# A change to a kernel

A Trainium2 kernel in Tile for eight cores. Each change is traced through the code before it is run; then its result is given, and at the end why.

## The inputs

From the reference program:

~~~python
kernel_name = 'mk_macaron_d1_jaxref_r4_8cde1e'
~~~

The reference program's inputs, by name, type and shape, before any split over the cores:

~~~text
L0_attn_x: bfloat16 [2, 2048, 256]
L0_attn_in_proj_w: bfloat16 [1024, 256]
L0_attn_conv_w: bfloat16 [512, 4]
L0_attn_conv_b: bfloat16 [512]
L0_attn_x_proj_w: bfloat16 [96, 512]
L0_attn_dt_proj_w: bfloat16 [512, 64]
L0_attn_dt_proj_b: bfloat16 [512]
L0_attn_A_log: bfloat16 [512, 16]
L0_attn_D: bfloat16 [512]
L0_attn_out_proj_w: bfloat16 [256, 512]
L0_attn_c_fc_w: bfloat16 [512, 256]
L0_attn_c_proj_w: bfloat16 [256, 512]
L0_ffn_gate_w: bfloat16 [8, 256]
L0_ffn_gate_b: bfloat16 [8]
L0_ffn_W1: bfloat16 [8, 256, 1024]
L0_ffn_b1: bfloat16 [8, 1024]
L0_ffn_W2: bfloat16 [8, 1024, 256]
L0_ffn_b2: bfloat16 [8, 256]
~~~

## The kernel

This version passes the check below. Parts that the changes do not touch are left out, as marked.

~~~python
from contextlib import ExitStack, contextmanager
import concourse.bass as bass
import concourse.tile as tile
from concourse import mybir
from concourse.kernels.custom_comms.mesh import (
    tile_mesh_allgather_device,
    tile_mesh_alltoall_device,
    tile_mesh_reducescatter_device,
)
BF = mybir.dt.bfloat16
F32 = mybir.dt.float32
U32 = mybir.dt.uint32
# ... lines 13 to 16 left out
G8 = [list(range(8))]
CAP = 640
NH = 10
RMS_EPS = 1.1920928955078125e-07
def input_shard_spec():
# ... lines 22 to 39 stand in the diff
        self.tc, self.nc, self.ins, self.out = tc, tc.nc, ins, outs[0]
        self.cst = es.enter_context(tc.sbuf_pool(name="cst", bufs=1))
        self.keep = es.enter_context(tc.sbuf_pool(name="keep", bufs=1))
        self.st = es.enter_context(tc.sbuf_pool(name="st", bufs=3))
        self.dr = es.enter_context(tc.tile_pool(name="dr", bufs=1, space=bass.MemoryType.DRAM))
        self.pa = es.enter_context(tc.psum_pool(name="pa", bufs=4))
        self.pb = es.enter_context(tc.psum_pool(name="pb", bufs=4))
        self.nt = 0
    def ps(self, shape, dt=F32, pool=None):
        self.nt += 1
        if pool is None:
            return self.pa.tile(shape, dt, name=f"psa{self.nt}", tag="a")
        return pool.tile(shape, dt, name=f"psb{self.nt}", tag="b")
    def setup(self):
        nc, ins, c = self.nc, self.ins, self.cst
        self.pid = nc.partition_id()
# ... lines 56 to 62 stand in the diff
        nc.scalar.dma_start(out=self.gbb[:], in_=ins["L0_ffn_gate_b"][:].unsqueeze(0))
        self.W1 = c.tile([128, 2, 1024], BF, name="W1")
        nc.sync.dma_start(out=self.W1[:], in_=ins["L0_ffn_W1"][0].rearrange("(k p) f -> p k f", p=128))
        self.W2 = c.tile([128, 8, 256], BF, name="W2")
        nc.sync.dma_start(out=self.W2[:], in_=ins["L0_ffn_W2"][0].rearrange("(k p) d -> p k d", p=128))
        self.b1b = c.tile([8, 128], BF, name="b1b")
        nc.scalar.dma_start(out=self.b1b[:], in_=ins["L0_ffn_b1"][0].rearrange("(k p) -> k p", p=128))
        self.b2 = c.tile([1, 256], BF, name="b2")
        nc.scalar.dma_start(out=self.b2[:], in_=ins["L0_ffn_b2"][:, :])
        self.idf = c.tile([128, 128], F32, name="idf")
        nc.gpsimd.memset(self.idf[:], 1.0)
        nc.gpsimd.affine_select(out=self.idf[:], in_=self.idf[:], pattern=[[-1, 128]], compare_op=ALU.is_equal,
                                fill=0.0, base=0, channel_multiplier=1)
        self.idb = c.tile([128, 128], BF, name="idb")
        nc.vector.tensor_copy(self.idb[:], self.idf[:])
# ... lines 78 to 85 left out
        nc.gpsimd.affine_select(out=self.U[:], in_=self.ones[:], pattern=[[1, 128]], compare_op=ALU.is_ge,
                                fill=0.0, base=0, channel_multiplier=-1)
        io = c.tile([128, 128], I32, name="io_i")
        nc.gpsimd.iota(io[:], pattern=[[1, 128]], base=0, channel_multiplier=0)
        self.iof = c.tile([128, 128], F32, name="iof")
        nc.vector.tensor_copy(self.iof[:], io[:])
        iop = c.tile([128, 1], I32, name="iop_i")
        nc.gpsimd.iota(iop[:], pattern=[[0, 1]], base=0, channel_multiplier=1)
        self.iop = c.tile([128, 1], F32, name="iop")
        nc.vector.tensor_copy(self.iop[:], iop[:])
        self.ecol = c.tile([128, 1], F32, name="ecol")
        nc.vector.tensor_copy(self.ecol[:], self.iof[:, bass.ds(self.pid, 1)])
        self.h128 = c.tile([128, NH], F32, name="h128")
# ... lines 99 to 104 stand in the diff
        for i in range(2):
            d = self.dr.tile([4096, 256], BF, name=f"part{i}")
            self.part.append(d)
        gwf = c.tile([8, 256], F32, name="gwf")
        nc.vector.tensor_copy(gwf[:], self.gw[:])
        self.gwT = c.tile([128, 2, 8], F32, name="gwT")
        p = self.ps([128, 2, 8])
        for k in range(2):
            nc.tensor.transpose(p[:, k, :], gwf[:, k * 128:(k + 1) * 128], self.idf[0:8, 0:8])
# ... lines 114 to 118 left out
        p = self.ps([128, 8])
        nc.tensor.transpose(p[:], b1f[:], self.idf[0:8, 0:8])
        self.b1 = c.tile([128, 8], F32, name="b1")
        nc.vector.tensor_copy(self.b1[:], p[:])
    def tr(self, dst, srcs, ev):
        nc = self.nc
        n, w = len(srcs), srcs[0].shape[0]
        rows = srcs[0].shape[1]
        p = self.ps([rows, n, w], BF)
        for i, s in enumerate(srcs):
            nc.tensor.transpose(p[:, i, :], s, self.idb[0:w, 0:w])
        if ev == "v":
            nc.vector.tensor_copy(dst, p[:])
        else:
            nc.scalar.copy(dst, p[:])
# ... lines 134 to 151 stand in the diff
        wo = c.tile([128, 2, 512], BF, name="wo")
        ld.dma_start(out=wo[:], in_=ins["L0_attn_out_proj_w"].rearrange("(k p) e -> p k e", p=128))
        cf = c.tile([128, 4, 256], BF, name="cf")
# ... lines 155 to 192 stand in the diff
                inst.ins, o.ins.name,
                mybir.DependencyInfo(mybir.DependencyClass.Sync, mybir.DependencyReason.DATA),
                reason="start order")
    def zero_part(self, li, *others):
        dv = self.part[li][:, :].rearrange("(p r) d -> p (r d)", p=128)
        self.zeroed[li] = [self.nc.sync.dma_start(out=dv[:, j * 2048:(j + 1) * 2048], in_=self.zero[:])
                           for j in range(4)]
        for d in self.zeroed[li]:
# ... lines 201 to 209 stand in the diff
    def rsqrt(self, out, v, e):
        nc = self.nc
        nc.scalar.activation(out[:], v, AF.Ln, bias=self.eps[:, e:e + 1])
# ... lines 213 to 245 stand in the diff
        old = {k: getattr(self, k, None) for k in pools}
        with ExitStack() as es:
            for k, n in pools.items():
                setattr(self, k, es.enter_context(self.tc.sbuf_pool(name=f"{name}_{k}", bufs=n, reuse_waits="tile")))
            yield
        for k, v in old.items():
            setattr(self, k, v)
    def moe(self, x, li, out):
        with self.scope(f"moe{li}", wk=1, rot=3):
            self.moe_body(x, li, out)
    def moe_body(self, x, li, out):
        nc, tc, wk, rot = self.nc, self.tc, self.wk, self.rot
# ... lines 258 to 281 left out
        nc.vector.tensor_tensor(ex[:], srt[:], srt[:, :, 0:1].to_broadcast([128, 4, 8]), ALU.subtract)
        nc.scalar.activation(ex[:], ex[:], AF.Exp)
        z = wk.tile([128, 4, 1], F32, name=f"z{li}", tag="z")
        nc.vector.reduce_sum(z[:], ex[:], axis=AX.X)
        nc.vector.reciprocal(z[:], z[:])
# ... lines 287 to 304 stand in the diff
        if li == 0:
            self.zero_part(0, self.gate_i)
        cs = self.ps([128, 64])
        nc.tensor.matmul(cs[:], self.U[:], Mv, start=True, stop=True)
        tot = self.ps([128, 64])
# ... lines 310 to 312 left out
        inc = wk.tile([128, 2, 32], F32, name=f"inc{li}", tag="inc")
        for c in range(2):
            nc.vector.tensor_tensor_scan(inc[:, c, :], tots[:, c, :], tots[:, c, :], 0.0, ALU.add, ALU.bypass)
        pos = wk.tile([128, 2, 32], F32, name=f"pos{li}", tag="pos")
        nc.vector.tensor_tensor(inc[:], inc[:], tots[:], ALU.subtract)
        nc.vector.scalar_tensor_tensor(pos[:].rearrange("p c g -> p (c g)"), cs[:], -1.0,
                                       inc[:].rearrange("p c g -> p (c g)"), ALU.add, ALU.add)
        keep = wk.tile([128, 2, 32], F32, name=f"keep{li}", tag="keep")
        nc.vector.scalar_tensor_tensor(keep[:], pos[:], float(CAP), M[:], ALU.is_lt, ALU.mult)
        sl = wk.tile([128, 2, 32], F32, name=f"sl{li}", tag="sl")
        for c in range(2):
            nc.vector.scalar_tensor_tensor(sl[:, c, :], pos[:, c, :], float(1 + c * CAP), keep[:, c, :],
                                           ALU.add, ALU.mult)
# ... lines 326 to 332 stand in the diff
        nc.vector.memset(ge[:, :, NH:NH + 1], 0.0)
        nc.vector.tensor_tensor(ge[:, :, 0:NH], slot[:].unsqueeze(2).to_broadcast([128, 32, NH]),
                                self.h128[:].unsqueeze(1).to_broadcast([128, 32, NH]), ALU.is_ge)
        oh = wk.tile([128, 32, NH], F32, name=f"oh{li}", tag="oh")
        nc.vector.tensor_tensor(oh[:], ge[:, :, 0:NH], ge[:, :, 1:NH + 1], ALU.subtract)
        nh = wk.tile([128, 32], F32, name=f"nh{li}", tag="nh")
        nc.vector.reduce_sum(nh[:], ge[:, :, 1:NH], axis=AX.X)
        lo = wk.tile([128, 32], F32, name=f"lo{li}", tag="lo")
# ... lines 341 to 347 stand in the diff
        for s in range(4):
            nc.vector.tensor_tensor(ohl[:, s * 8:(s + 1) * 8, :],
                                    lo[:, s * 8:(s + 1) * 8].unsqueeze(2).to_broadcast([128, 8, 128]),
                                    self.iof[:].unsqueeze(1).to_broadcast([128, 8, 128]), ALU.is_equal)
        inv = self.ps([128, 3, NH])
        for g in range(32):
            nc.tensor.matmul(inv[:].rearrange("p a b -> p (a b)"), ohl[:, g, :],
                             R[:, g].rearrange("p a b -> p (a b)"), start=(g == 0), stop=(g == 31))
        sv = wk.tile([128, 3, NH], F32, name=f"sv{li}", tag="sv")
        nc.vector.tensor_copy(sv[:], inv[:])
        tokf = wk.tile([128, NH], F32, name=f"tokf{li}", tag="tokf")
        nc.vector.scalar_tensor_tensor(tokf[:], sv[:, 1, :], 128.0, sv[:, 0, :], ALU.mult, ALU.add)
        gi = wk.tile([128, NH], U32, name=f"gi{li}", tag="gi")
        nc.vector.tensor_scalar(gi[:], tokf[:], -128.0, 0.0, ALU.add, ALU.max)
        emp = wk.tile([128, NH], F32, name=f"emp{li}", tag="emp")
        nc.vector.tensor_scalar(emp[:], tokf[:], 128.0, 16384.0, ALU.is_lt, ALU.mult)
        si = wk.tile([128, NH], U32, name=f"si{li}", tag="si")
# ... lines 365 to 367 left out
        for ch in range(NH // 2):
# ... lines 369 to 389 left out
            for s in range(2):
# ... lines 391 to 398 left out
                sc = nc.gpsimd.indirect_dma_start(out=part[:, :],
# ... lines 400 to 407 left out
        with tc.collective(replica_groups=G8, shared_outs=[r[:] for r in rcv], sems=2) as cc:
            inc = []
            for i in range(2):
                inc.append(cc.remote_dma_broadcast_einops(rcv[i][:], pv[:, 2 * i:2 * i + 2], remote_sem=cc.sems[i],
                                                          rearrange="R S k p d -> S p R k d"))
                self.after(cc.last_trigger, *scat)
            for i in range(2):
                cc.wait_inc(cc.sems[i], inc[i], acquire=[rcv[i][:]])
        for i in range(2):
            p = self.ps([128, 512], pool=self.pb)
            for r in range(8):
                nc.tensor.matmul(p[:], self.idb[:], rcv[i][:, r].rearrange("p k d -> p (k d)"),
                                 start=(r == 0), stop=(r == 7))
            nc.vector.scalar_tensor_tensor(out[:, 2 * i:2 * i + 2, :].rearrange("p k d -> p (k d)"), p[:], 0.5,
# ... lines 422 to 602 stand in the diff
        self.setup()
        x1 = self.keep.tile([128, 4, 256], F32, name="x1")
        self.moe(self.xin, 0, x1)
# ... lines 606 to 620 stand in the diff
~~~

## The check

Each version is built for the chip and then run in the instruction-level simulator with its race detector on. The run must end, and the outputs must be finite and agree with the reference within bounds. A version can fail by a data race, a semaphore race, a deadlock, NaN or inf, wrong values, a read of memory that it has not written, or a refusal by the build. The simulator fills memory that was never written with NaN and refuses most reads of bytes that still belong to an earlier tile. Tile gives a tile its slot at its first write; tiles of one tag take their slots in the order in which the code first writes them, while other ready work may be reordered; a deadlock over slots is found when the kernel is built.

## Change 1, to the kernel above

~~~diff
--- before.py
+++ after.py
@@ -22,18 +22,14 @@
     q = ("core_b", "hbm")
     a = ("core_a", "core_b", "hbm")
     return {
-        "L0_attn_x": ("core_a", q, None),
+        "L0_attn_x": ("core_a", None, None),
         "L0_ffn_W1": (a, None, None),
         "L0_ffn_b1": (a, None),
         "L0_ffn_W2": (a, None, None),
         "L0_ffn_b2": (a, None),
-        "L0_attn_conv_w": (q, None),
-        "L0_attn_conv_b": (q,),
-        "L0_attn_x_proj_w": (None, q),
         "L0_attn_dt_proj_w": (q, None),
         "L0_attn_dt_proj_b": (q,),
         "L0_attn_A_log": (q, None),
-        "L0_attn_D": (q,),
     }
 class K:
     def __init__(self, tc, ins, outs, es):
@@ -56,7 +52,10 @@
         self.b4 = (self.pid // 4) * 4
         self.q = self.pid % 4
         self.xin = c.tile([128, 4, 256], BF, name="xin")
-        nc.sync.dma_start(out=self.xin[:], in_=ins["L0_attn_x"][0].rearrange("(k p) d -> p k d", p=128))
+        for h in range(2):
+            nc.sync.dma_start(out=self.xin[:, 2 * h:2 * h + 2, :],
+                              in_=ins["L0_attn_x"][0, bass.ds(self.q * 256 + h * 1024, 256), :]
+                              .rearrange("(k p) d -> p k d", p=128))
         self.gw = c.tile([8, 256], BF, name="gw")
         nc.scalar.dma_start(out=self.gw[:], in_=ins["L0_ffn_gate_w"][:, :])
         self.gbb = c.tile([1, 8], BF, name="gbb")
@@ -99,6 +98,11 @@
         nc.vector.tensor_scalar(self.h128[:], self.iof[:, 0:NH], 128.0, None, ALU.mult)
         self.m32 = c.tile([128, 32], F32, name="m32")
         nc.vector.reduce_sum(self.m32[:], self.idf[:].rearrange("p (j t) -> p t j", j=4), axis=AX.X)
+        self.blk = c.tile([128, 32], F32, name="blk")
+        for b in range(2):
+            nc.vector.tensor_copy(
+                self.blk[:, b * 16:(b + 1) * 16].rearrange("p (h q k) -> p h q k", h=2, k=2),
+                self.iof[:, b * 16 + 1:b * 16 + 17].rearrange("p (q h k) -> p h q k", h=2, k=2))
         self.zero = c.tile([128, 2048], BF, name="zero")
         nc.vector.memset(self.zero[:], 0.0)
         self.part, self.zeroed = [], {}
@@ -134,18 +138,17 @@
     def setup_mamba(self):
         nc, ins, c = self.nc, self.ins, self.cst
         ld = nc.sync
-        winx = c.tile([128, 256], BF, name="winx")
-        ld.dma_start(out=winx[:], in_=ins["L0_attn_in_proj_w"][bass.ds(self.q * 128, 128), :])
-        winz = c.tile([128, 256], BF, name="winz")
-        ld.dma_start(out=winz[:], in_=ins["L0_attn_in_proj_w"][bass.ds(self.q * 128 + 512, 128), :])
-        small = c.tile([128, 4 + 1 + 1 + 16 + 1], BF, name="small")
+        win = c.tile([128, 8, 256], BF, name="win")
+        ld.dma_start(out=win[:], in_=ins["L0_attn_in_proj_w"].rearrange("(k p) d -> p k d", p=128))
+        small = c.tile([128, 4, 6], BF, name="small")
+        own = c.tile([128, 17], BF, name="own")
         with nc.allow_non_contiguous_dma("small vectors"):
-            ld.dma_start(out=small[:, 0:4], in_=ins["L0_attn_conv_w"][:, :])
-            ld.dma_start(out=small[:, 4:5], in_=ins["L0_attn_conv_b"][:].unsqueeze(1))
-            ld.dma_start(out=small[:, 5:6], in_=ins["L0_attn_dt_proj_b"][:].unsqueeze(1))
-            ld.dma_start(out=small[:, 6:22], in_=ins["L0_attn_A_log"][:, :])
-            ld.dma_start(out=small[:, 22:23], in_=ins["L0_attn_D"][:].unsqueeze(1))
-        xpw = c.tile([96, 128], BF, name="xpw")
+            ld.dma_start(out=small[:, :, 0:4], in_=ins["L0_attn_conv_w"].rearrange("(k p) c -> p k c", p=128))
+            ld.dma_start(out=small[:, :, 4:5], in_=ins["L0_attn_conv_b"].rearrange("(k p o) -> p k o", p=128, o=1))
+            ld.dma_start(out=small[:, :, 5:6], in_=ins["L0_attn_D"].rearrange("(k p o) -> p k o", p=128, o=1))
+            ld.dma_start(out=own[:, 0:16], in_=ins["L0_attn_A_log"][:, :])
+            ld.dma_start(out=own[:, 16:17], in_=ins["L0_attn_dt_proj_b"][:].unsqueeze(1))
+        xpw = c.tile([96, 512], BF, name="xpw")
         ld.dma_start(out=xpw[:], in_=ins["L0_attn_x_proj_w"][:, :])
         dtw = c.tile([128, 64], BF, name="dtw")
         ld.dma_start(out=dtw[:], in_=ins["L0_attn_dt_proj_w"][:, :])
@@ -155,38 +158,41 @@
         ld.dma_start(out=cf[:], in_=ins["L0_attn_c_fc_w"].rearrange("(k p) d -> p k d", p=128))
         cp = c.tile([128, 2, 512], BF, name="cp")
         ld.dma_start(out=cp[:], in_=ins["L0_attn_c_proj_w"].rearrange("(k p) e -> p k e", p=128))
-        sm = c.tile([128, 23], F32, name="sm")
-        nc.vector.tensor_copy(sm[:], small[:])
-        self.conv_b, self.dt_b = sm[:, 4:5], sm[:, 5:6]
+        self.sm = c.tile([128, 4, 6], F32, name="sm")
+        nc.vector.tensor_copy(self.sm[:], small[:])
+        so = c.tile([128, 17], F32, name="so")
+        nc.vector.tensor_copy(so[:], own[:])
+        self.dt_b = so[:, 16:17]
         self.A = c.tile([128, 16], F32, name="A")
-        nc.scalar.activation(self.A[:], sm[:, 6:22], AF.Exp)
+        nc.scalar.activation(self.A[:], so[:, 0:16], AF.Exp)
         nc.vector.tensor_scalar(self.A[:], self.A[:], -1.0, None, ALU.mult)
-        self.diagD = c.tile([128, 128], BF, name="diagD")
-        nc.vector.tensor_scalar(self.diagD[:], self.idf[:], sm[:, 22:23], None, ALU.mult)
-        wk4 = c.tile([128, 4, 256], BF, name="wk4")
-        for k in range(4):
-            nc.vector.tensor_scalar(wk4[:, k, :], winx[:], sm[:, k:k + 1], None, ALU.mult)
-        self.WkT = c.tile([128, 4, 2, 128], BF, name="WkT")
-        for k in range(4):
-            self.tr(self.WkT[:, k], [wk4[:, k, 0:128], wk4[:, k, 128:256]], "v")
-        self.WzT = c.tile([128, 2, 128], BF, name="WzT")
-        self.tr(self.WzT[:], [winz[:, 0:128], winz[:, 128:256]], "v")
-        self.xpT = c.tile([128, 1, 96], BF, name="xpT")
-        self.tr(self.xpT[:], [xpw[:]], "v")
+        self.WkT = c.tile([128, 4, 4, 2, 128], BF, name="WkT")
+        for m in range(4):
+            wk4 = c.tile([128, 4, 256], BF, name=f"wk4_{m}", tag=f"wk4_{m % 2}")
+            for k in range(4):
+                nc.vector.tensor_scalar(wk4[:, k, :], win[:, m, :], self.sm[:, m, k:k + 1], None, ALU.mult)
+            self.tr(self.WkT[:, m].rearrange("p a b c -> p (a b) c"),
+                    [wk4[:, k, h * 128:(h + 1) * 128] for k in range(4) for h in range(2)], "s" if m % 2 else "v")
+        self.WzT = c.tile([128, 4, 2, 128], BF, name="WzT")
+        self.tr(self.WzT[:].rearrange("p a b c -> p (a b) c"),
+                [win[:, 4 + m, h * 128:(h + 1) * 128] for m in range(4) for h in range(2)], "s")
+        self.xpT = c.tile([128, 4, 96], BF, name="xpT")
+        p = self.ps([128, 4, 96], BF)
+        for m in range(4):
+            nc.tensor.transpose(p[:, m, :], xpw[:, m * 128:(m + 1) * 128], self.idb[0:96, 0:96])
+        for lo, hi, to in ((0, 64, 0), (80, 96, 64), (64, 80, 80)):
+            nc.vector.tensor_copy(self.xpT[:, :, to:to + hi - lo], p[:, :, lo:hi])
         self.dtT = c.tile([64, 1, 128], BF, name="dtT")
         self.tr(self.dtT[:], [dtw[:]], "v")
         self.woT = c.tile([128, 4, 256], BF, name="woT")
         self.cfT = c.tile([128, 2, 512], BF, name="cfT")
         self.cpT = c.tile([128, 4, 256], BF, name="cpT")
-        for j in range(4):
-            self.tr(self.woT[:, j].rearrange("p (a b) -> p a b", a=2),
-                    [wo[:, k, j * 128:(j + 1) * 128] for k in range(2)], "s")
-            self.tr(self.cpT[:, j].rearrange("p (a b) -> p a b", a=2),
-                    [cp[:, k, j * 128:(j + 1) * 128] for k in range(2)], "s")
-        for k in range(2):
-            self.tr(self.cfT[:, k].rearrange("p (a b) -> p a b", a=4),
-                    [cf[:, j, k * 128:(k + 1) * 128] for j in range(4)], "s")
-        self.sel = self.idb[0:96, 64:96]
+        self.tr(self.woT[:].rearrange("p j (a b) -> p (j a) b", a=2),
+                [wo[:, k, j * 128:(j + 1) * 128] for j in range(4) for k in range(2)], "s")
+        self.tr(self.cpT[:].rearrange("p j (a b) -> p (j a) b", a=2),
+                [cp[:, k, j * 128:(j + 1) * 128] for j in range(4) for k in range(2)], "v")
+        self.tr(self.cfT[:].rearrange("p k (a b) -> p (k a) b", a=4),
+                [cf[:, j, k * 128:(k + 1) * 128] for k in range(2) for j in range(4)], "s")
     def after(self, inst, *others):
         for o in others:
             self.tc.add_manual_dep(
@@ -201,9 +207,10 @@
             self.after(d, *others)
     def stats(self, x, name):
         nc = self.nc
-        st = self.st.tile([128, 4, 6], F32, name=f"{name}_st", tag="bnst")
-        mv = self.st.tile([128, 4, 2], F32, name=f"{name}_mv", tag="bnmv")
-        for k in range(4):
+        n = x.shape[1]
+        st = self.st.tile([128, n, 6], F32, name=f"{name}_st", tag=f"bnst{n}")
+        mv = self.st.tile([128, n, 2], F32, name=f"{name}_mv", tag=f"bnmv{n}")
+        for k in range(n):
             nc.vector.bn_stats(st[:, k, :], x[:, k, :])
             nc.vector.bn_aggr(mv[:, k, :], st[:, k, :])
         return mv
@@ -213,33 +220,35 @@
         nc.scalar.activation(out[:], out[:], AF.Exp, scale=-0.5)
     def layernorm(self, out, x, name, out2=None, rms2=False):
         nc = self.nc
+        n = x.shape[1]
         mv = self.stats(x, name)
-        rs = self.st.tile([128, 4, 1], F32, name=f"{name}_rs", tag="rs")
+        rs = self.st.tile([128, n, 1], F32, name=f"{name}_rs", tag=f"rs{n}")
         self.rsqrt(rs, mv[:, :, 1:2], 0)
         if out2 is not None:
             r2 = rs
             if rms2:
-                ms = self.st.tile([128, 4, 1], F32, name=f"{name}_ms", tag="ms")
+                ms = self.st.tile([128, n, 1], F32, name=f"{name}_ms", tag=f"ms{n}")
                 nc.vector.tensor_tensor(ms[:], rs[:], rs[:], ALU.mult)
                 nc.vector.tensor_tensor(ms[:], ms[:], mv[:, :, 1:2], ALU.mult)
-                r2 = self.st.tile([128, 4, 1], F32, name=f"{name}_r2", tag="r2")
+                r2 = self.st.tile([128, n, 1], F32, name=f"{name}_r2", tag=f"r2{n}")
                 self.rsqrt(r2, ms[:], 1)
                 nc.vector.tensor_tensor(r2[:], r2[:], rs[:], ALU.mult)
-            nm = self.st.tile([128, 4, 1], F32, name=f"{name}_nm", tag="nm")
+            nm = self.st.tile([128, n, 1], F32, name=f"{name}_nm", tag=f"nm{n}")
             nc.vector.scalar_tensor_tensor(nm[:], mv[:, :, 0:1], -1.0, r2[:], ALU.mult, ALU.mult)
-            for k in range(4):
+            for k in range(n):
                 nc.scalar.activation(out2[:, k, :], x[:, k, :], AF.Identity, bias=nm[:, k, :], scale=r2[:, k, :])
-        for k in range(4):
+        for k in range(n):
             nc.vector.tensor_scalar(out[:, k, :], x[:, k, :], mv[:, k, 0:1], rs[:, k, :], ALU.subtract, ALU.mult)
     def rmsnorm(self, out, x, name):
         nc = self.nc
+        n = x.shape[1]
         mv = self.stats(x, name)
-        ms = self.st.tile([128, 4, 1], F32, name=f"{name}_ms", tag="ms")
+        ms = self.st.tile([128, n, 1], F32, name=f"{name}_ms", tag=f"ms{n}")
         nc.vector.tensor_tensor(ms[:], mv[:, :, 0:1], mv[:, :, 0:1], ALU.mult)
         nc.vector.tensor_tensor(ms[:], ms[:], mv[:, :, 1:2], ALU.add)
-        rs = self.st.tile([128, 4, 1], F32, name=f"{name}_rs", tag="rs")
+        rs = self.st.tile([128, n, 1], F32, name=f"{name}_rs", tag=f"rs{n}")
         self.rsqrt(rs, ms[:], 1)
-        for k in range(4):
+        for k in range(n):
             nc.vector.tensor_scalar(out[:, k, :], x[:, k, :], rs[:, k, :], None, ALU.mult)
     @contextmanager
     def scope(self, name, **pools):
@@ -287,18 +296,20 @@
         rt = wk.tile([128, 4, 4], F32, name=f"rt{li}", tag="rt")
         nc.vector.tensor_copy(rt[:, :, 0:2], idx[:, :, 0:2])
         rt_i = nc.vector.tensor_tensor(rt[:, :, 2:4], ex[:, :, 0:2], z[:].to_broadcast([128, 4, 2]), ALU.mult)
-        ra = wk.tile([128, 8, 16], F32, name=f"ra{li}", tag="ra")
+        ra = wk.tile([128, 2, 8, 8], F32, name=f"ra{li}", tag="ra")
         with tc.collective(replica_groups=G8, shared_outs=[ra[:], xd[:, :]], sems=2) as cc:
-            n0 = cc.remote_dma_broadcast_einops(ra[:], rt[:].rearrange("p a b -> p (a b)"), remote_sem=cc.sems[0],
-                                                repeat="R p c -> S p R c")
+            n0 = cc.remote_dma_broadcast_einops(ra[:], rt[:].rearrange("p (h k) c -> p h (k c)", h=2),
+                                                remote_sem=cc.sems[0], repeat="R p h c -> S p h R c")
             n1 = cc.remote_dma_broadcast_einops(xd[:, :], xnb[:], remote_sem=cc.sems[1],
                                                 repeat="R p k d -> S (R k p) d")
             cc.wait_inc(cc.sems[0], n0, acquire=[ra[:]])
             cc.wait_inc(cc.sems[1], n1, acquire=[xd[:, :]])
-        rav = ra[:].rearrange("p r (k c) -> p (r k) c", c=4)
+        rav = ra[:].rearrange("p h (b q) (k c) -> p b h (q k) c", b=2, c=4)
+        def by_token(t):
+            return t.rearrange("p (b h g) -> p b h g", b=2, h=2)
         M = wk.tile([128, 2, 32], BF, name=f"M{li}", tag="M")
         for c in range(2):
-            m_i = nc.vector.tensor_scalar(M[:, c, :], rav[:, :, c], self.ecol[:], None, ALU.is_equal)
+            m_i = nc.vector.tensor_scalar(by_token(M[:, c, :]), rav[:, :, :, :, c], self.ecol[:], None, ALU.is_equal)
             if c == 0:
                 self.gate_i = m_i
         Mv = M[:].rearrange("p c g -> p (c g)")
@@ -326,7 +337,8 @@
         slot = wk.tile([128, 32], F32, name=f"slot{li}", tag="slot")
         nc.vector.scalar_tensor_tensor(slot[:], sl[:, 0, :], -1.0, sl[:, 1, :], ALU.add, ALU.add)
         pr = wk.tile([128, 2, 32], F32, name=f"pr{li}", tag="pr")
-        nc.vector.tensor_tensor(pr[:], rav[:, :, 2:4].rearrange("p g c -> p c g"), keep[:], ALU.mult)
+        for c in range(2):
+            nc.vector.tensor_tensor(by_token(pr[:, c, :]), rav[:, :, :, :, 2 + c], by_token(keep[:, c, :]), ALU.mult)
         prob = wk.tile([128, 32], F32, name=f"prob{li}", tag="prob")
         nc.vector.tensor_tensor(prob[:], pr[:, 0, :], pr[:, 1, :], ALU.add)
         ge = wk.tile([128, 32, NH + 1], F32, name=f"ge{li}", tag="ge")
@@ -341,7 +353,7 @@
         nc.vector.scalar_tensor_tensor(lo[:], nh[:], -128.0, slot[:], ALU.mult, ALU.add)
         R = wk.tile([128, 32, 3, NH], BF, name=f"R{li}", tag="R")
         nc.gpsimd.tensor_scalar(R[:, :, 0, :], oh[:], self.iop[:], None, ALU.mult)
-        nc.gpsimd.tensor_tensor(R[:, :, 1, :], oh[:], self.iof[:, 1:33].unsqueeze(2).to_broadcast([128, 32, NH]),
+        nc.gpsimd.tensor_tensor(R[:, :, 1, :], oh[:], self.blk[:].unsqueeze(2).to_broadcast([128, 32, NH]),
                                 ALU.mult)
         nc.gpsimd.tensor_tensor(R[:, :, 2, :], oh[:], prob[:].unsqueeze(2).to_broadcast([128, 32, NH]), ALU.mult)
         ohl = wk.tile([128, 32, 128], BF, name=f"ohl{li}", tag="ohl")
@@ -422,181 +434,191 @@
                                            x[:, 2 * i:2 * i + 2, :].rearrange("p k d -> p (k d)"),
                                            ALU.mult, ALU.add)
     def mamba(self, x1, x2):
-        with self.scope("mb", wk=1):
+        nc = self.nc
+        with self.scope("mb", wk=1, rot=3, rot2=2):
             wk = self.wk
-            self.u = wk.tile([128, 2048], BF, name="u")
-            self.zs = wk.tile([128, 2048], BF, name="zs")
+            self.xh = wk.tile([128, 2, 2, 259], BF, name="xh")
+            self.hal = wk.tile([128, 2, 9, 6], BF, name="hal")
+            nc.vector.memset(self.hal[:, :, 0, :], 0.0)
             self.dt = wk.tile([128, 2048], F32, name="dt")
             self.BT = wk.tile([128, 2, 8, 16], F32, name="BT")
             self.dtuT = wk.tile([128, 2, 8, 128], BF, name="dtuT")
-            self.cd = [self.dr.tile([16, 1024], BF, name=f"cd{i}") for i in range(2)]
-            with self.scope("mbf", wk=1, rot=3):
-                self.mamba_front(x1, x2)
-            with self.scope("mbs", wk=1, rot=3, rot2=2):
-                self.mamba_scan()
-                self.mamba_back(x2)
-    def mamba_front(self, x1, x2):
-        nc, tc, wk, rot = self.nc, self.tc, self.wk, self.rot
-        u, zs, dt = self.u, self.zs, self.dt
-        base = self.b4 * 512
-        xm = wk.tile([128, 4, 256], BF, name="xm")
-        self.layernorm(x2, x1, "xm", out2=xm, rms2=True)
-        xmT = wk.tile([128, 2, 512], BF, name="xmT")
+            self.us = [wk.tile([128, 8, 256], BF, name=f"us{h}") for h in range(2)]
+            self.zs = [wk.tile([128, 4, 256], BF, name=f"zs{h}") for h in range(2)]
+            self.ur = [wk.tile([128, 8, 256], BF, name=f"ur{h}") for h in range(2)]
+            self.dl = [wk.tile([64, 8, 256], BF, name=f"dl{h}") for h in range(2)]
+            self.Ba = [wk.tile([128, 8, 32], F32, name=f"Ba{h}") for h in range(2)]
+            self.cd = [self.dr.tile([8, 16, 256], BF, name=f"cd{h}") for h in range(2)]
+            self.hl = wk.tile([128, 16], BF, name="hl")
+            for h in range(2):
+                self.project(h, x1, x2)
+            nc.scalar.preload_act_table_set("natural_log_exp_and_others")
+            self.steps(0)
+            self.scan(0)
+            self.steps(1)
+            self.back(0, x1, x2)
+            self.scan(1)
+            self.back(1, x1, x2)
+    def project(self, h, x1, x2):
+        nc, tc, wk = self.nc, self.tc, self.wk
+        sl = slice(2 * h, 2 * h + 2)
+        xh, us = self.xh, self.us[h]
+        xm = wk.tile([128, 2, 256], BF, name=f"xm{h}")
+        self.layernorm(x2[:, sl], x1[:, sl], f"xm{h}", out2=xm, rms2=True)
+        p = self.ps([128, 2, 2, 128], BF)
         for k in range(2):
-            self.tr(xmT[:, k].rearrange("p (a b) -> p a b", a=4),
-                    [xm[:, t, k * 128:(k + 1) * 128] for t in range(4)], "s" if k else "v")
-        ev = wk.tile([128, 2, 8, 512], BF, name="ev")
-        tile_mesh_allgather_device(tc, ev[:], xmT[:], "R p k t -> S p k R t", replica_groups=G8)
-        evf = ev[:].rearrange("p k r t -> p k (r t)")
-        xdp = [wk.tile([96, 1024], BF, name=f"xdp{i}") for i in range(2)]
-        xda = [wk.tile([96, 8, 1024], BF, name=f"xda{i}") for i in range(2)]
-        for tb in range(4):
-            cols = slice(tb * 512, (tb + 1) * 512)
-            p = self.ps([128, 512])
-            first = True
-            for k in (3, 2, 1, 0):
-                sh = 3 - k
-                c0 = sh if tb == 0 else 0
-                for kb in range(2):
-                    nc.tensor.matmul(p[:, c0:512], self.WkT[:, k, kb, :],
-                                     evf[:, kb, bass.ds(base + (tb * 512 + c0 - sh), 512 - c0)],
-                                     start=first, stop=(k == 0 and kb == 1))
-                    first = False
-            i_u = nc.scalar.activation(u[:, cols], p[:], AF.Silu, bias=self.conv_b)
-            p = self.ps([96, 512])
-            nc.tensor.matmul(p[:], self.xpT[:, 0, :], u[:, cols], start=True, stop=True)
-            nc.vector.tensor_copy(xdp[tb // 2][:, (tb % 2) * 512:(tb % 2 + 1) * 512], p[:])
-        self.zero_part(1, i_u)
-        for tb in range(4):
-            p = self.ps([128, 512])
-            for kb in range(2):
-                nc.tensor.matmul(p[:], self.WzT[:, kb, :], evf[:, kb, bass.ds(base + tb * 512, 512)],
-                                 start=(kb == 0), stop=(kb == 1))
-            nc.scalar.activation(zs[:, tb * 512:(tb + 1) * 512], p[:], AF.Silu)
-        with tc.collective(replica_groups=G8, shared_outs=[x[:] for x in xda], sems=2) as cc:
-            inc = [cc.remote_dma_broadcast_einops(xda[i][:], xdp[i][:], remote_sem=cc.sems[i],
-                                                  repeat="R p t -> S p R t") for i in range(2)]
-            for i in range(2):
-                cc.wait_inc(cc.sems[i], inc[i], acquire=[xda[i][:]])
-        nc.scalar.preload_act_table_set("natural_log_exp_and_others")
-        b1k = self.b4 * 1024
-        for hf in range(2):
-            xf = xda[hf][:].rearrange("p r t -> p (r t)")
-            for t2 in range(2):
-                sl = slice(hf * 1024 + t2 * 512, hf * 1024 + (t2 + 1) * 512)
-                p = self.ps([128, 512])
-                for j in range(4):
-                    nc.tensor.matmul(p[:], self.dtT[:, 0, :], xf[0:64, bass.ds(b1k + (j * 1024 + t2 * 512), 512)],
-                                     start=(j == 0), stop=(j == 3))
-                m = rot.tile([128, 512], F32, name=f"spm{hf}{t2}", tag="spm")
-                nc.vector.tensor_scalar(m[:], p[:], self.dt_b, 30.0, ALU.add, ALU.min)
-                nc.scalar.activation(m[:], m[:], AF.Exp)
-                nc.scalar.activation(m[:], m[:], AF.Ln, bias=1.0)
-                nc.vector.scalar_tensor_tensor(dt[:, sl], p[:], self.dt_b, m[:], ALU.add, ALU.max)
-                dtu = rot.tile([128, 512], BF, name=f"dtu{hf}{t2}", tag="dtu")
-                nc.vector.tensor_tensor(dtu[:], dt[:, sl], u[:, sl], ALU.mult)
-                self.tr(self.dtuT[:, hf, t2 * 4:(t2 + 1) * 4, :], [dtu[:, c * 128:(c + 1) * 128] for c in range(4)], "s")
-            p = self.ps([128, 8, 16])
-            for c in range(8):
-                for j in range(4):
-                    nc.tensor.matmul(p[:, c, :], xf[:, bass.ds(b1k + (j * 1024 + c * 128), 128)],
-                                     self.idb[0:96, 64:80], start=(j == 0), stop=(j == 3))
-            nc.vector.tensor_copy(self.BT[:, hf], p[:])
-            cr = rot.tile([16, 1024], BF, name=f"cr{hf}", tag="cr")
-            for t2 in range(2):
-                p = self.ps([16, 512])
-                for j in range(4):
-                    nc.tensor.matmul(p[:], self.idb[0:96, 80:96],
-                                     xf[:, bass.ds(b1k + (j * 1024 + t2 * 512), 512)],
-                                     start=(j == 0), stop=(j == 3))
-                nc.vector.tensor_copy(cr[:, t2 * 512:(t2 + 1) * 512], p[:])
-            nc.sync.dma_start(out=self.cd[hf][:, :], in_=cr[:])
-    def mamba_scan(self):
-        nc, tc, wk, rot, rot2 = self.nc, self.tc, self.wk, self.rot, self.rot2
-        u, zs, dt = self.u, self.zs, self.dt
-        hl = wk.tile([128, 16], BF, name="hl")
-        ys = self.ys = wk.tile([128, 8, 512], BF, name="ys")
-        n = 0
-        for hf in range(2):
-            t0 = hf * 1024
-            yp = [self.ps([128, 512], pool=self.pb) for _ in range(2)]
-            for t2 in range(2):
-                nc.tensor.matmul(yp[t2][:], self.diagD[:], u[:, t0 + t2 * 512:t0 + (t2 + 1) * 512],
-                                 start=True, stop=False)
-            for sg in range(4):
-                Cb = rot2.tile([128, 4, 1024], BF, name=f"Cb{hf}{sg}", tag="Cb")
-                nc.sync.dma_start(out=Cb[:], in_=self.cd[hf][4 * sg:4 * sg + 4, :].unsqueeze(0)
-                                  .to_broadcast([128, 4, 1024]))
-                D = rot2.tile([128, 8, 4, 32], BF, name=f"D{hf}{sg}", tag="D")
-                (nc.vector if hf + sg == 0 else nc.gpsimd).tensor_tensor(
-                    D[:], self.m32[:].unsqueeze(1).unsqueeze(1).to_broadcast([128, 8, 4, 32]),
-                    self.BT[:, hf, :, 4 * sg:4 * sg + 4].unsqueeze(3).to_broadcast([128, 8, 4, 32]), ALU.mult)
-                dB = rot2.tile([128, 4, 8, 4, 32], BF, name=f"dB{hf}{sg}", tag="dB")
-                for cq in range(2):
-                    for j in range(4):
-                        p = self.ps([128, 4, 4, 32])
-                        for c in range(4):
-                            nc.tensor.matmul(p[:, c], self.dtuT[32 * j:32 * j + 32, hf, cq * 4 + c, :],
-                                             D[32 * j:32 * j + 32, cq * 4 + c, :, :], start=True, stop=True,
-                                             tile_position=(32 * j, 0))
-                        nc.scalar.copy(dB[:, :, cq * 4:cq * 4 + 4, j, :], p[:].rearrange("p c s t -> p s c t"))
-                H = rot2.tile([128, 4, 1024], BF, name=f"H{hf}{sg}", tag="H")
-                for si in range(4):
-                    s = sg * 4 + si
-                    dA = rot.tile([128, 1024], F32, name=f"dA{hf}_{s}", tag="dA")
-                    nc.scalar.activation(dA[:], dt[:, t0:t0 + 1024], AF.Exp, scale=self.A[:, s:s + 1])
-                    nc.vector.tensor_tensor_scan(H[:, si, :], dA[:],
-                                                 dB[:, si].rearrange("p c j t -> p (c j t)"),
-                                                 hl[:, s:s + 1] if hf else 0.0, ALU.mult, ALU.add)
-                    g = rot.tile([128, 1024], BF, name=f"g{hf}_{s}", tag="g")
-                    (nc.vector if s % 8 == 7 else nc.gpsimd).tensor_tensor(g[:], H[:, si, :], Cb[:, si, :], ALU.mult)
-                    for t2 in range(2):
-                        nc.tensor.matmul(yp[t2][:], self.idb[:], g[:, t2 * 512:(t2 + 1) * 512],
-                                         start=False, stop=(s == 15))
-                if hf == 0:
-                    nc.scalar.copy(hl[:, 4 * sg:4 * sg + 4], H[:, :, 1023])
-            for t2 in range(2):
-                tb = hf * 2 + t2
-                nc.vector.tensor_tensor(ys[:, tb, :], yp[t2][:], zs[:, tb * 512:(tb + 1) * 512], ALU.mult)
-                nc.vector.tensor_copy(ys[:, 4 + tb, :], ys[:, tb, :])
-    def mamba_back(self, x2):
-        nc, tc, wk = self.nc, self.tc, self.wk
-        base = self.b4 * 512
-        yr = wk.tile([128, 8, 512], BF, name="yr")
-        tile_mesh_alltoall_device(tc, yr[:], self.ys[:], replica_groups=G8)
-        yrf = yr[:].rearrange("p r t -> p (r t)")
-        for t in range(4):
+            for t in range(2):
+                nc.tensor.transpose(p[:, k, t, :], xm[:, t, k * 128:(k + 1) * 128], self.idb[:])
+        nc.vector.tensor_copy(xh[:, :, h, 3:259], p[:].rearrange("p k t c -> p k (t c)"))
+        hs = wk.tile([128, 6], BF, name=f"hs{h}")
+        nc.vector.tensor_copy(hs[:].rearrange("p (k c) -> p k c", k=2), xh[:, :, h, 256:259])
+        ha = wk.tile([128, 8, 6], BF, name=f"ha{h}")
+        tile_mesh_allgather_device(tc, ha[:], hs[:], "R p c -> S p R c", replica_groups=G8)
+        nc.vector.tensor_copy(self.hal[:, :, 4 * h + 1:4 * h + 5, :], ha[:].rearrange("p (b q) c -> p b q c", b=2))
+        hv = self.hal[:].rearrange("p b n c -> p (b n) c")
+        nc.vector.tensor_copy(xh[:, :, h, 0:3].unsqueeze(1),
+                              hv[:, bass.ds((self.pid // 4) * 9 + (self.q + 4 * h), 1), :]
+                              .rearrange("p o (k c) -> p o k c", k=2))
+        for m2 in range(2):
+            p = self.ps([128, 2, 256])
+            for m in range(2):
+                for k in range(2):
+                    nc.tensor.matmul(p[:, m, :], self.WzT[:, 2 * m2 + m, k, :], xh[:, k, h, 3:259],
+                                     start=(k == 0), stop=(k == 1))
+            nc.scalar.activation(self.zs[h][:, 2 * m2:2 * m2 + 2, :], p[:], AF.Silu)
+        for m in range(4):
             p = self.ps([128, 256])
             for j in range(4):
-                nc.tensor.matmul(p[:], yrf[:, bass.ds(base + (j * 512 + t * 128), 128)], self.woT[:, j, :],
-                                 start=(j == 0), stop=(j == 3))
-            nc.vector.tensor_tensor(x2[:, t, :], x2[:, t, :], p[:], ALU.add)
-    def mlp(self, x3):
-        with self.scope("mlp", wk=1, rot=3):
-            self.mlp_body(x3)
-    def mlp_body(self, x3):
+                for k in range(2):
+                    nc.tensor.matmul(p[:], self.WkT[:, m, j, k, :], xh[:, k, h, j:j + 256],
+                                     start=(j == 0 and k == 0), stop=(j == 3 and k == 1))
+            nc.scalar.activation(us[:, m, :], p[:], AF.Silu, bias=self.sm[:, m, 4:5])
+            nc.vector.tensor_copy(us[:, 4 + m, :], us[:, m, :])
+        p = self.ps([80, 256])
+        for m in range(4):
+            nc.tensor.matmul(p[:], self.xpT[:, m, 0:80], us[:, m, :], start=(m == 0), stop=(m == 3))
+        xl = wk.tile([80, 256], BF, name=f"xl{h}")
+        nc.vector.tensor_copy(xl[:], p[:])
+        p = self.ps([128, 2, 16])
+        for t in range(2):
+            for m in range(4):
+                nc.tensor.matmul(p[:, t, :], us[:, m, t * 128:(t + 1) * 128], self.xpT[:, m, 80:96],
+                                 start=(m == 0), stop=(m == 3))
+        bt = wk.tile([128, 32], F32, name=f"bt{h}")
+        nc.vector.tensor_copy(bt[:], p[:].rearrange("p t s -> p (t s)"))
+        ur, dl, Ba, cd = self.ur[h], self.dl[h], self.Ba[h], self.cd[h]
+        with tc.collective(replica_groups=G8, shared_outs=[ur[:], dl[:], Ba[:], cd[:, :, :]], sems=4) as cc:
+            n = [cc.remote_dma_broadcast_einops(ur[:], us[:], remote_sem=cc.sems[0], rearrange="R p S t -> S p R t"),
+                 cc.remote_dma_broadcast_einops(dl[:], xl[0:64, :], remote_sem=cc.sems[1], repeat="R p t -> S p R t"),
+                 cc.remote_dma_broadcast_einops(Ba[:], bt[:], remote_sem=cc.sems[2], repeat="R p t -> S p R t"),
+                 cc.remote_dma_broadcast_einops(cd[:, :, :], xl[64:80, :], remote_sem=cc.sems[3],
+                                                repeat="R p t -> S R p t")]
+            for i, o in ((1, dl[:]), (0, ur[:]), (2, Ba[:]), (3, cd[:, :, :])):
+                cc.wait_inc(cc.sems[i], n[i], acquire=[o])
+    def steps(self, h):
+        nc, rot = self.nc, self.rot
+        b1k = self.b4 * 256
+        dlf = self.dl[h][:].rearrange("p r t -> p (r t)")
+        urf = self.ur[h][:].rearrange("p r t -> p (r t)")
+        nc.vector.tensor_copy(self.BT[:, h].rearrange("p (r k) s -> p r (k s)", r=4),
+                              self.Ba[h][:, bass.ds(self.b4, 4), :])
+        for t2 in range(2):
+            sl = slice(h * 1024 + t2 * 512, h * 1024 + (t2 + 1) * 512)
+            p = self.ps([128, 512])
+            nc.tensor.matmul(p[:], self.dtT[:, 0, :], dlf[:, bass.ds(b1k + t2 * 512, 512)], start=True, stop=True)
+            m = rot.tile([128, 512], F32, name=f"spm{h}{t2}", tag="spm")
+            nc.vector.tensor_scalar(m[:], p[:], self.dt_b, 30.0, ALU.add, ALU.min)
+            nc.scalar.activation(m[:], m[:], AF.Exp)
+            nc.scalar.activation(m[:], m[:], AF.Ln, bias=1.0)
+            nc.vector.scalar_tensor_tensor(self.dt[:, sl], p[:], self.dt_b, m[:], ALU.add, ALU.max)
+            dtu = rot.tile([128, 512], BF, name=f"dtu{h}{t2}", tag="dtu")
+            nc.vector.tensor_tensor(dtu[:], self.dt[:, sl], urf[:, bass.ds(b1k + t2 * 512, 512)], ALU.mult)
+            self.tr(self.dtuT[:, h, t2 * 4:(t2 + 1) * 4, :], [dtu[:, c * 128:(c + 1) * 128] for c in range(4)], "s")
+    def scan(self, h):
+        nc, tc, wk, rot, rot2 = self.nc, self.tc, self.wk, self.rot, self.rot2
+        t0 = h * 1024
+        yp = [self.ps([128, 512], pool=self.pb) for _ in range(2)]
+        for sg in range(4):
+            Cb = rot2.tile([128, 4, 1024], BF, name=f"Cb{h}{sg}", tag="Cb")
+            for s in range(4):
+                nc.sync.dma_start(out=Cb[:, s].rearrange("p (r t) -> p r t", r=4),
+                                  in_=self.cd[h][bass.ds(self.b4, 4), 4 * sg + s, :].unsqueeze(0)
+                                  .to_broadcast([128, 4, 256]))
+            D = rot2.tile([128, 8, 4, 32], BF, name=f"D{h}{sg}", tag="D")
+            (nc.vector if h + sg == 0 else nc.gpsimd).tensor_tensor(
+                D[:], self.m32[:].unsqueeze(1).unsqueeze(1).to_broadcast([128, 8, 4, 32]),
+                self.BT[:, h, :, 4 * sg:4 * sg + 4].unsqueeze(3).to_broadcast([128, 8, 4, 32]), ALU.mult)
+            dB = rot2.tile([128, 4, 8, 4, 32], BF, name=f"dB{h}{sg}", tag="dB")
+            for cq in range(2):
+                for j in range(4):
+                    p = self.ps([128, 4, 4, 32])
+                    for c in range(4):
+                        nc.tensor.matmul(p[:, c], self.dtuT[32 * j:32 * j + 32, h, cq * 4 + c, :],
+                                         D[32 * j:32 * j + 32, cq * 4 + c, :, :], start=True, stop=True,
+                                         tile_position=(32 * j, 0))
+                    nc.scalar.copy(dB[:, :, cq * 4:cq * 4 + 4, j, :], p[:].rearrange("p c s t -> p s c t"))
+            H = rot2.tile([128, 4, 1024], BF, name=f"H{h}{sg}", tag="H")
+            for si in range(4):
+                s = sg * 4 + si
+                dA = rot.tile([128, 1024], F32, name=f"dA{h}_{s}", tag="dA")
+                nc.scalar.activation(dA[:], self.dt[:, t0:t0 + 1024], AF.Exp, scale=self.A[:, s:s + 1])
+                sc = nc.vector.tensor_tensor_scan(H[:, si, :], dA[:], dB[:, si].rearrange("p c j t -> p (c j t)"),
+                                                  self.hl[:, s:s + 1] if h else 0.0, ALU.mult, ALU.add)
+                if h == 0 and s == 4:
+                    self.zero_part(1, sc)
+                g = rot.tile([128, 1024], BF, name=f"g{h}_{s}", tag="g")
+                (nc.vector if s % 8 == 7 else nc.gpsimd).tensor_tensor(g[:], H[:, si, :], Cb[:, si, :], ALU.mult)
+                for t2 in range(2):
+                    nc.tensor.matmul(yp[t2][:], self.idb[:], g[:, t2 * 512:(t2 + 1) * 512],
+                                     start=(s == 0), stop=(s == 15))
+            if h == 0:
+                nc.scalar.copy(self.hl[:, 4 * sg:4 * sg + 4], H[:, :, 1023])
+        ys = wk.tile([128, 8, 256], BF, name=f"ys{h}")
+        yr = wk.tile([128, 8, 256], BF, name=f"yr{h}")
+        for t2 in range(2):
+            for d in range(2):
+                nc.scalar.copy(ys[:, 4 * d + 2 * t2:4 * d + 2 * t2 + 2, :].rearrange("p r t -> p (r t)"), yp[t2][:])
+        tile_mesh_alltoall_device(tc, yr[:], ys[:], replica_groups=G8)
+        self.yr = yr
+    def back(self, h, x1, x2):
         nc, wk, rot = self.nc, self.wk, self.rot
-        hn = wk.tile([128, 4, 256], BF, name="hn")
-        self.rmsnorm(hn, x3, "hn")
-        hT = wk.tile([128, 2, 512], BF, name="hT")
+        sl = slice(2 * h, 2 * h + 2)
+        yg = wk.tile([128, 4, 256], BF, name=f"yg{h}")
+        for m in range(4):
+            nc.vector.scalar_tensor_tensor(yg[:, m:m + 1, :], self.us[h][:, m:m + 1, :], self.sm[:, m, 5:6],
+                                           self.yr[:, bass.ds(self.b4 + m, 1), :], ALU.mult, ALU.add)
+        nc.vector.tensor_tensor(yg[:], yg[:], self.zs[h][:], ALU.mult)
+        p = self.ps([128, 2, 256])
+        for t in range(2):
+            for m in range(4):
+                nc.tensor.matmul(p[:, t, :], yg[:, m, t * 128:(t + 1) * 128], self.woT[:, m, :],
+                                 start=(m == 0), stop=(m == 3))
+        nc.vector.tensor_tensor(x2[:, sl, :], x2[:, sl, :], p[:], ALU.add)
+        hn = wk.tile([128, 2, 256], BF, name=f"hn{h}")
+        self.rmsnorm(hn, x2[:, sl], f"hn{h}")
+        hT = wk.tile([128, 2, 256], BF, name=f"hT{h}")
+        p = self.ps([128, 2, 2, 128], BF)
         for k in range(2):
-            self.tr(hT[:, k].rearrange("p (a b) -> p a b", a=4),
-                    [hn[:, t, k * 128:(k + 1) * 128] for t in range(4)], "s" if k else "v")
-        hd = wk.tile([128, 4, 512], BF, name="hd")
-        for e in range(4):
-            p = self.ps([128, 512])
-            for k in range(2):
-                nc.tensor.matmul(p[:], self.cfT[:, k, e * 128:(e + 1) * 128], hT[:, k, :],
-                                 start=(k == 0), stop=(k == 1))
-            r = rot.tile([128, 512], F32, name=f"mr{e}", tag="spm")
+            for t in range(2):
+                nc.tensor.transpose(p[:, k, t, :], hn[:, t, k * 128:(k + 1) * 128], self.idb[:])
+        nc.scalar.copy(hT[:], p[:].rearrange("p k t c -> p k (t c)"))
+        nc.gpsimd.tensor_tensor(x1[:, sl, :], x1[:, sl, :], x2[:, sl, :], ALU.add)
+        hd = wk.tile([128, 4, 256], BF, name=f"hd{h}")
+        for e2 in range(2):
+            p = self.ps([128, 2, 256])
+            for e in range(2):
+                for k in range(2):
+                    nc.tensor.matmul(p[:, e, :], self.cfT[:, k, (2 * e2 + e) * 128:(2 * e2 + e + 1) * 128], hT[:, k, :],
+                                     start=(k == 0), stop=(k == 1))
+            r = rot.tile([128, 2, 256], F32, name=f"mr{h}{e2}", tag="spm")
             nc.scalar.activation(r[:], p[:], AF.Relu)
-            nc.vector.tensor_tensor(hd[:, e, :], r[:], r[:], ALU.mult)
-        for t in range(4):
-            p = self.ps([128, 256])
+            nc.vector.tensor_tensor(hd[:, 2 * e2:2 * e2 + 2, :], r[:], r[:], ALU.mult)
+        p = self.ps([128, 2, 256])
+        for t in range(2):
             for e in range(4):
-                nc.tensor.matmul(p[:], hd[:, e, t * 128:(t + 1) * 128], self.cpT[:, e, :],
+                nc.tensor.matmul(p[:, t, :], hd[:, e, t * 128:(t + 1) * 128], self.cpT[:, e, :],
                                  start=(e == 0), stop=(e == 3))
-            nc.vector.tensor_tensor(x3[:, t, :], x3[:, t, :], p[:], ALU.add)
+        nc.vector.tensor_tensor(x1[:, sl, :], x1[:, sl, :], p[:], ALU.add)
     def run(self):
         nc, tc = self.nc, self.tc
         nc.scalar.preload_act_table_set("natural_log_exp_and_others")
@@ -606,15 +628,16 @@
         self.setup_mamba()
         x2 = self.keep.tile([128, 4, 256], F32, name="x2")
         self.mamba(x1, x2)
-        self.mlp(x2)
-        nc.vector.tensor_tensor(x1[:], x1[:], x2[:], ALU.add)
         xo = self.keep.tile([128, 4, 256], BF, name="xo")
         self.moe(x1, 1, xo)
-        xa = self.keep.tile([128, 8, 1024], BF, name="xa")
-        tile_mesh_allgather_device(tc, xa[:], xo[:].rearrange("p k d -> p (k d)"), "R p c -> S p R c",
-                                   replica_groups=G8)
-        ov = self.out[:, :, :].flatten_outer_dims().rearrange("(r k p) d -> p (r k) d", p=128, k=4)
-        nc.sync.dma_start(out=ov, in_=xa[:].rearrange("p r (k d) -> p (r k) d", k=4))
+        for h in range(2):
+            xa = self.keep.tile([128, 8, 512], BF, name=f"xa{h}")
+            tile_mesh_allgather_device(tc, xa[:], xo[:, 2 * h:2 * h + 2, :].rearrange("p k d -> p (k d)"),
+                                       "R p c -> S p R c", replica_groups=G8)
+            for b in range(2):
+                (nc.sync if b else nc.scalar).dma_start(
+                    out=self.out[b, h * 1024:(h + 1) * 1024, :].rearrange("(q k p) d -> p (q k) d", p=128, k=2),
+                    in_=xa[:, b * 4:(b + 1) * 4, :].rearrange("p q (k d) -> p (q k) d", k=2))
 def kernel(tc, ins, outs):
     with ExitStack() as es:
         K(tc, ins, outs, es).run()
~~~

### Trace

1. The diff, in order.
- Input spec: x and the conv, x_proj and D weights lose their `q` shard.
- `xin`: two DMAs per core, rows `q*256 + h*1024`.
- `blk` [128,32] F32 is added to `cst`.
- `setup_mamba`: `win`, `small`, `xpw`, `WkT`, `WzT`, `xpT` cover all four channel blocks. Transposes come eight to a PSUM tile.
- `stats`, `layernorm`, `rmsnorm`: `n = x.shape[1]`, with tags suffixed by `n`.
- `moe_body`: `ra` [128,2,8,8], `by_token`, `pr` as a loop, `R` from `blk`.
- Mamba and MLP become `project`, `steps`, `scan`, `back` per half, in one scope `mb` with `wk=1, rot=3, rot2=2`.
- Output: two `xa` tiles of 8192 B and four stores.

2. Token order. Is `blk` consistent with `xd`? `"R p k d -> S (R k p) d"` puts block k' of rank R at row block 4R+k', with k' = 2h+k and R = 4b+q. So the block number is 16b+4q+2h+k. `blk` copies `iof[:, b*16+1 : b*16+17]` read as (q h k) into (h q k): for b=0, h=1, q=0, k=0 the source column is 1+2, so block 2 plus one. `rav` gives (b, h, (q k)). For fixed h, the q stride is 8 and the k stride 4, and 2·4 = 8, so (q k) merges. The orders agree.

3. Halo. `hal` entry 0 is zeroed. Entries 4h+1..4h+4 take the last three columns of ranks q=0..3. The read takes `(pid//4)*9 + q + 4h`. For h=0, q=0 it is the zero entry; for h=1, q=0 it is entry 4, the tail of half 0's rank 3; for h=1, q=3 it is entry 7, block 6. Every entry read was written first, by the memset or by `ha` of this half or the one before. Tap j reads `xh[:, k, h, j:j+256]`, ending at column 258 for j=3, inside 259.

4. x_proj order. `xpT` takes (0..64→0), (80..96→64), (64..80→80). Hence `xl[0:64]` is the dt input, `xl[64:80]` is C and `xpT[:, m, 80:96]` gives B. `cd` takes C and `Ba` takes B. In `BT`, "(r k) s" takes four ranks of 32 values from `b4`, which is 8 by 16. Consistent.

5. PSUM. `tr` with eight sources uses 8·128·2 = 2048 B, one bank. In `p` [128,2,256] F32 (2048 B) the groups m=0 and m=1 share a bank and quadrants. Does the second start spoil the first? The Trainium skill's PSUM page says a first matmul clears written bits but not data. Group 0 has issued its stop before group 1 starts, so nothing accumulates onto cleared bits. `yp` now starts at `s == 0`, and each of the two is its own bank. All PSUM reads are by VectorE or ScalarE; the new GpSimd add in `back` has only SBUF operands.

6. Exchange. In `project` there are four sems, one per broadcast, each waited with its own `n[i]`. `us[:, 4+m]` repeats `us[:, m]`, so destinations S=m and S=4+m both get channel block m. `yr` index `b4+m` picks the sender holding channel block m of the same sequence. `self.yr` is read by `back(0)` before `scan(1)` rebinds it.

7. Tags. Names such as `us0`, `us1` with `wk=1`: do they share a slot? The earlier `xdp{i}` and `xda{i}` in a bufs=1 pool were live together, so an untagged tile with its own name has its own slot. `wk4_0` is reused at m=2 after the transposes of m=0, which wait on nothing later.

8. Space. Formerly `mbf` and `mbs` were successive scopes reusing the same bytes; now one scope holds everything. Bytes per partition:
- `wk`: xh 2080, hal 224, dt 8192, BT 1024, dtuT 4096, us 8192, zs 4096, ur 8192, dl 8192 (64 partitions still reserve all 128), Ba 2048, hl 32, xm 2048, hs 64, ha 192, xl 1024, bt 256, ys 8192, yr 8192, yg 4096, hn 2048, hT 2048, hd 4096. Sum 78624.
- `rot`: spm 2048, dtu 1024, dA 4096, g 2048 = 9216, times 3 = 27648.
- `rot2`: Cb 8192, D 2048, dB 8192, H 8192 = 26624, times 2 = 53248.
The scope needs 159520.

9. The pools beneath it.
- `cst`, base part: xin 2048, gw 512, gbb 32, W1 4096, W2 4096, b1b 256, b2 512, idf 512, idb 256, io 512, iof 512, small columns about 160, m32 128, blk 128, zero 4096, gwf 1024, gwT and b1 about 96. About 18976; some tiles lie in left-out lines and are not counted.
- `cst`, mamba part: win 4096, small and own 128, xpw 1024, dtw 128, wo, cf, cp 6144, sm, so, A 256, WkT 8192, wk4 twice 4096, WzT 2048, xpT 768, dtT 256, woT, cfT, cpT 6144. Sum 33280.
- `cst` is therefore at least about 52256.
- `keep`: x1 4096, x2 4096, xo 2048, xa 16384 = 26624.
Total at least 159520 + 52256 + 26624 = 238400, before `st`.

10. Against the limit. The Trainium skill's SBUF page gives 224 KiB active per partition on trn2 (229376 B) and about 208 KiB usable after the descriptor scratch (212992 B). The total passes both. Does late placement of `xo` and `xa` rescue it? Taking out those 18432 B leaves 219968, still about 7 KB over 212992. Can dead `cst` tiles such as `win` give their bytes to `mb`? They have their own names in a pool open for the whole kernel, so no printed line frees them to another pool.

11. The former layout for comparison. `mb` held 21504. `mbs` added ys 8192, yr 8192, hl 32, rot 18432 and rot2 53248, about 109600 in all. The new scope is about 50 KB larger and `cst` also grows, chiefly by `WkT`, `win` and `wk4`. The overrun comes from this change.

12. Weighing. The indices, halo, token order, semaphores and PSUM groups close. The space total does not, and it is met at build time, before any run. The doubt left is whether the allocator reserves each pool in full. The forecast is a refusal by the build for lack of SBUF space.

Verdict before the run: the build refuses it (chance of passing: 35 in 100).

### Result

The version was refused by the build.

~~~text
ValueError: Not enough space for pool "mb_rot2" with 52 kb per partition, max_allocated=0 in MemoryType.SB. There was 24.25 kb per partition left
Pool allocated at kernel.py:294
~~~

## Trying a fix

Steps 8 to 10 found it. The 52 kb of "mb_rot2" are step 8's 53248 B; 24.25 kb were left, so 27.75 KiB are missing. The whole-kernel pools `cst` and `keep` hold `xa` and setup staging dead during `mb`; scoping them elsewhere keeps every buffer count.

~~~diff
--- before.py
+++ after.py
@@ -139,5 +139,5 @@
         nc, ins, c = self.nc, self.ins, self.cst
         ld = nc.sync
-        win = c.tile([128, 8, 256], BF, name="win")
+        win = self.su.tile([128, 8, 256], BF, name="win")
         ld.dma_start(out=win[:], in_=ins["L0_attn_in_proj_w"].rearrange("(k p) d -> p k d", p=128))
         small = c.tile([128, 4, 6], BF, name="small")
@@ -149,13 +149,13 @@
             ld.dma_start(out=own[:, 0:16], in_=ins["L0_attn_A_log"][:, :])
             ld.dma_start(out=own[:, 16:17], in_=ins["L0_attn_dt_proj_b"][:].unsqueeze(1))
-        xpw = c.tile([96, 512], BF, name="xpw")
+        xpw = self.su.tile([96, 512], BF, name="xpw")
         ld.dma_start(out=xpw[:], in_=ins["L0_attn_x_proj_w"][:, :])
         dtw = c.tile([128, 64], BF, name="dtw")
         ld.dma_start(out=dtw[:], in_=ins["L0_attn_dt_proj_w"][:, :])
-        wo = c.tile([128, 2, 512], BF, name="wo")
+        wo = self.su.tile([128, 2, 512], BF, name="wo")
         ld.dma_start(out=wo[:], in_=ins["L0_attn_out_proj_w"].rearrange("(k p) e -> p k e", p=128))
-        cf = c.tile([128, 4, 256], BF, name="cf")
+        cf = self.su.tile([128, 4, 256], BF, name="cf")
         ld.dma_start(out=cf[:], in_=ins["L0_attn_c_fc_w"].rearrange("(k p) d -> p k d", p=128))
-        cp = c.tile([128, 2, 512], BF, name="cp")
+        cp = self.su.tile([128, 2, 512], BF, name="cp")
         ld.dma_start(out=cp[:], in_=ins["L0_attn_c_proj_w"].rearrange("(k p) e -> p k e", p=128))
         self.sm = c.tile([128, 4, 6], F32, name="sm")
@@ -169,5 +169,5 @@
         self.WkT = c.tile([128, 4, 4, 2, 128], BF, name="WkT")
         for m in range(4):
-            wk4 = c.tile([128, 4, 256], BF, name=f"wk4_{m}", tag=f"wk4_{m % 2}")
+            wk4 = self.su.tile([128, 4, 256], BF, name=f"wk4_{m}", tag=f"wk4_{m % 2}")
             for k in range(4):
                 nc.vector.tensor_scalar(wk4[:, k, :], win[:, m, :], self.sm[:, m, k:k + 1], None, ALU.mult)
@@ -626,11 +626,16 @@
         x1 = self.keep.tile([128, 4, 256], F32, name="x1")
         self.moe(self.xin, 0, x1)
-        self.setup_mamba()
+        with self.scope("setup", su=1):
+            self.setup_mamba()
         x2 = self.keep.tile([128, 4, 256], F32, name="x2")
         self.mamba(x1, x2)
         xo = self.keep.tile([128, 4, 256], BF, name="xo")
         self.moe(x1, 1, xo)
+        with self.scope("fin", fin=1):
+            self.finish(xo)
+    def finish(self, xo):
+        nc, tc = self.nc, self.tc
         for h in range(2):
-            xa = self.keep.tile([128, 8, 512], BF, name=f"xa{h}")
+            xa = self.fin.tile([128, 8, 512], BF, name=f"xa{h}")
             tile_mesh_allgather_device(tc, xa[:], xo[:, 2 * h:2 * h + 2, :].rearrange("p k d -> p (k d)"),
                                        "R p c -> S p R c", replica_groups=G8)
~~~

The two `xa` tiles take 16384 B out of `keep`; `win`, `xpw`, `wo`, `cf`, `cp` and both `wk4` slots take 15360 B out of `cst`. Together that is 31744 B against a shortage of 28416 B, leaving 3328 B. The staging is read only inside `setup_mamba`. New risks are waits on bytes shared with `moe0` and `mb`, and faults in the new exchanges that the refusal hid, which weigh more than the space count. Chance of passing: 70 in 100.

The patched version passed the check.

The run confirms that the space fits and that the exchanges hidden by the refusal pass; the patched version was not run on a chip. The patch cures the fault for the check and keeps every buffer count. It gives up the staging's own bytes: its loads may now wait for `moe0` tiles, and `mb` tiles for the transposes. No run tested either move alone, but 15360 B or 16384 B falls short of 28416 B.

## Why change 1 failed

The rule is that an open pool's full size stays reserved, tiles written only after the scope included. It follows from the message and the repair: without the `xa` move the patch saves 15360 B, under the 28416 B missing, so `keep` must have counted `xa` while `mb` was open. Before the change, the successive scopes `mbf` and `mbs` reused the same bytes, and `mlp` reused bytes of the closed `mb`; change 1 holds their work in one open scope and also enlarges `cst`. The repair lowers real demand and silences no check.

On a chip. The build refuses this version, so no program exists and nothing reaches a chip.

The trace in hindsight. Step 1's "eight to a PSUM tile" is loose, since the transposes for `xpT` come four to a tile and `dtT` has one. Steps 8 to 10 decided it. Without `rot2` the counted total is 185152 B; the 24832 B left bring it to 209984, about 3 KB under the 212992 of step 10, which `st` and left-out `cst` tiles may fill (likely). Step 11's 109600 also holds, and its "about 50 KB" is 49920 B. Step 9 rested partly on left-out lines and said so. The message and the patched version together settle step 12's doubt whether pools are reserved in full, and step 10's question about late placement of `xa`: written late in `keep` it still counts, and its move to a later scope frees 16384 B, too little alone. Steps 2 to 6 concern execution, which the refused version never reached; the patched version, which leaves those lines as they were, passed.

To carry over. When a change merges successive tile scopes into one or gives tiles a name per half, add up every open pool in bytes, including tiles in an outer pool that are written only after the scope, against the usable SBUF per partition.
